# A change to a kernel

A Trainium2 kernel in raw Bass. Each change is traced through the code before it is run; then its result is given, and at the end why.

## The inputs

The reference program's inputs, by name, type and shape:

~~~text
x: float32 [1250, 512]
src: int32 [41250]
dst: int32 [41250]
edge_attr_8: float32 [41250, 8]
L0_gnn_ln_g: float32 [512]
L0_gnn_ln_b: float32 [512]
L0_gnn_Wq: float32 [512, 512]
L0_gnn_bq: float32 [512]
L0_gnn_Wk: float32 [512, 512]
L0_gnn_bk: float32 [512]
L0_gnn_Wv: float32 [512, 512]
L0_gnn_bv: float32 [512]
L0_gnn_W1: float32 [512, 512]
L0_gnn_b1: float32 [512]
L0_gnn_W2: float32 [512, 512]
L0_gnn_b2: float32 [512]
L0_mix_Wq: float32 [512, 512]
L0_mix_bq: float32 [512]
L0_mix_Wk: float32 [512, 512]
L0_mix_bk: float32 [512]
L0_mix_Wv: float32 [512, 512]
L0_mix_bv: float32 [512]
L0_mix_Wp: float32 [512, 512]
L0_mix_bp: float32 [512]
~~~

## The kernel

This version passes the check below. Parts that the changes do not touch are left out, as marked.

~~~python
import concourse.bass as bass
from concourse import mybir
from contextlib import ExitStack
F32 = mybir.dt.float32
BF16 = mybir.dt.bfloat16
I32 = mybir.dt.int32
U32 = mybir.dt.uint32
ALU = mybir.AluOpType
ACT = mybir.ActivationFunctionType
AX = mybir.AxisListType
N, D, H = 1250, 512, 8
HD = D // H
E = 41250
P = 128
NT = 10
NP = NT * P
LAST = N - (NT - 1) * P
# ... lines 18 to 20 left out
SCALE = HD ** -0.5
# ... lines 22 to 27 left out
HALO = 65
WIN = HALO + CJ
RING = 11
X = 110
COLS = N + X
CELLS = NP * COLS
FAR = 4.0e6
EMPTY = 1.2345678
BIG = 2.0 ** 126
FLOOR = -9.0e37
SLOTS = 16
AHEAD = tuple(57 * k + 85 for k in range(NCH))
EDGE = tuple(min(a, N) for a in AHEAD[:-1]) + (COLS,)
PARTS = tuple(-(-(b - a) // 57) for a, b in zip((0,) + EDGE, EDGE))
GROUPS = ((0, 512), (512, 512), (1024, COLS - 1024))
READY = (10, 19, 22)
NW = 3 * NT
NU = NW * 4
# ... lines 46 to 51 stand in the diff
    return PIECES[j][1] * P
def blocks(g):
    d0, n = GROUPS[g]
    return ((0, P, 8), (P, LAST, 9), (N - d0, X, None)) if g == 2 else tuple((i * P, P, d0 // P + i) for i in range(4))
def emptied(k):
    return 16 * sum(PARTS[k % 4:k + 1:4])
class Count:
    def __init__(self, eng, sem):
        self.eng, self.sem, self.n = eng, sem, 0
    def inc(self, instruction):
        instruction.then_inc(self.sem, 1)
        self.n += 1
    def link(self, instruction):
        self.inc(instruction)
        self.eng.wait_ge(self.sem, self.n)
TAU = []
for _j, (_t0, _n) in enumerate(PIECES):
    TAU += [("x", _j, k) for k in range(KC)]
# ... lines 70 to 84 left out
def gps_layer(nc, x, src, dst, w_edge, ln_g, ln_b, Wq, bq, Wk, bk, Wv, bv, W1, b1, W2, b2,
              mWq, mbq, mWk, mbk, mWv, mbv, mWp, mbp, out):
    ctx = ExitStack()
    with ctx:
        ctx.enter_context(nc.allow_non_contiguous_dma(reason="columns of biases; rows of edges"))
        def sb(name, shape, dt=F32):
            return ctx.enter_context(nc.sbuf_tensor(name, shape, dt))
        def sem(name):
            return ctx.enter_context(nc.semaphore(name))
# ... lines 94 to 96 left out
        kv_rows = dram("kv_rows", [N, 2 * D])
        q_rows = dram("q_rows", [NP, D])
        state = dram("state", [NP, SW])
        XRES = sb("XRES", [P, NT, D])
        KT = sb("KT", [P, KC, N])
# ... lines 102 to 114 left out
        iota = sb("iota", [P, P])
# ... lines 116 to 122 left out
        eps_c = sb("eps_c", [P, 1])
        MV = sb("MV", [P, NT, 2])
        stat = sb("stat", [P, 6])
        sq = sb("sq", [P, 2, NT])
        r1 = sb("r1", [P, NT])
        r2 = sb("r2", [P, NT])
        v2 = sb("v2", [P, NT])
        shift = sb("shift", [P, NT])
        gain = sb("gain", [P, NT])
        viol = sb("viol", [QL, 12])
        flag = sb("flag", [1, 1], I32)
        top = sb("top", [QL, 2, SLOTS])
        e_idx = sb("e_idx", [QL, SLOTS], U32)
        w_idx = sb("w_idx", [QL, SLOTS], U32)
        wx = sb("wx", [QL, SLOTS, H])
        xd = sb("xd", [X, NT], U32)
        MX = [sb(f"MX{g}", [P, NT, H]) for g in range(3)]
        DG = [sb(f"DG{g}", [P, NT, H]) for g in range(3)]
        den = sb("den", [P, NT, H])
        nmx = sb("nmx", [P, 4, 2])
# ... lines 143 to 155 stand in the diff
        slot = [ar(2048 * i, 2048).rearrange("p (k n) -> p k n", k=KC) for i in range(4)]
        xnT = ar(8192, 5120).rearrange("p (k n) -> p k n", k=KC)
        x2T = [ar(13312 + 2048 * i, 2048).rearrange("p (k n) -> p k n", k=KC) for i in range(2)]
        ta = ar(17408, 2048).rearrange("p (t d) -> p t d", t=4)
        stg = [ar(19520 + 512 * i, 512) for i in range(2)]
        KM = [ar(13312 + 512 * i, 512) for i in range(2)]
        VM = [ar(14336 + 520 * i, 520).rearrange("p (h c) -> p h c", h=H) for i in range(2)]
        zK = ar(19520, 512)
        eK = ar(20032, 512)
        eQ = [ar(17408 + 1024 * i, 512) for i in range(2)]
        rQ = [ar(17920 + 1024 * i, 512) for i in range(2)]
        valT = ar(8192, 2048).rearrange("p (k n) -> p k n", k=KC)
        W1T = ar(10240, 2048).rearrange("p (k n) -> p k n", k=KC)
        rec = [ar(13312 + 512 * i, 512) for i in range(2)]
        sWq, sWk, sWv, sMq = slot
        sMk, sMv, sMp, sW1 = slot[0], slot[1], slot[2], slot[3]
        sW2, W12 = slot[0], slot[1]
        kvBD = ar(12288, 512).rearrange("p (k n) -> p k n", k=KC)
        ksBD = ar(12800, 512).rearrange("p (k n) -> p k n", k=KC)
        iota_i = ar(20544, 330).bitcast(I32)
# ... lines 176 to 186 left out
        cell = QMN[0:QL, 4660:4990].rearrange("p (k j) -> p k j", k=NCH)
        oneslot = QMN[0:QL, 0:SLOTS * X].rearrange("p (s x) -> p s x", s=SLOTS)
        oc1 = QMN[0:QL, 4000:4160].rearrange("p (c s) -> p c s", c=NT)
        cum = QMN[0:QL, 4160:4320].rearrange("p (c s) -> p c s", c=NT)
        slm = QMN[0:QL, 4320:4480].rearrange("p (c s) -> p c s", c=NT)
        dmx = QMN[0:QL, 4480:4640].rearrange("p (c s) -> p c s", c=NT)
        tot = QMN[0:QL, 3040:3050]
        adj = QMN[0:QL, 3056:3066]
        sW = V[0:QL, 0:4, :].rearrange("p t d -> p (t d)")[:, 0:NCH * WIN].bitcast(I32).rearrange("p (k w) -> p k w", w=WIN)
        dW = V[0:QL, 4:8, :].rearrange("p t d -> p (t d)")[:, 0:NCH * WIN].bitcast(I32).rearrange("p (k w) -> p k w", w=WIN)
        dwin = KT[0:QL, 0:2, :].rearrange("p k n -> p (k n)")[:, 0:NCH * WIN].rearrange("p (k w) -> p k w", w=WIN)
        dtmp = KT[0:QL, 2:4, :].rearrange("p k n -> p (k n)")[:, 0:330].rearrange("p (k j) -> p k j", k=NCH)
        wchk = QT[0:QL, :, :].rearrange("p k n -> p (k n)")[:, 0:330 * H].rearrange("p (t h) -> p t h", h=H)
        PT = [[ar(1024 * i + 512 * hh, 512) for hh in range(2)] for i in range(2)]
        Wt = [ar(15392, 4096).rearrange("p (d h) -> p d h", h=H), ar(4096, 4096).rearrange("p (d h) -> p d h", h=H)]
        ws = [[ar(8192 + 1024 * i + 512 * hh, 512) for hh in range(2)] for i in range(2)]
        KVx = [ar(10240 + 1024 * i, 1024) for i in range(3)]
# ... lines 204 to 212 stand in the diff
        g_q = ar(11492, 512)
        g_kv = ar(12004, 1024, QL)
        g_st = ar(13028, SW)
        g_r = ar(13556, D + H, QL)
        g_b = ar(14076, H * QL, QL).rearrange("p (h e) -> p h e", h=H)
        g_pen = ar(15076, QL, QL)
        g_eq = ar(15201, QL, QL)
        g_of, g_last = ar(15326, 1, QL), ar(15327, 1, QL)
        g_sc, g_ws, g_tm, g_mn = (ar(15328 + 8 * i, H, QL) for i in range(4))
        g_df, g_ex = (ar(15360 + 16 * i, 16, QL) for i in range(2))
        g_prod = ar(19520, 512)
        g_new = ar(20032, SW, QL)
        g_o, g_d, g_wi = (ar(20560 + i, 1, QL).bitcast(U32) for i in range(3))
        g_rec = ar(20563, H)
        g_init = ar(20571, SW)
        bank = [ctx.enter_context(nc.psum_tensor(f"bank{i}", [P, 512], F32)) for i in range(8)]
        s_const = sem("consts_ready")
# ... lines 230 to 264 left out
        s_xn = sem("normed")
# ... lines 266 to 288 left out
        s_nm = sem("shift_ready")
        s_exp = sem("exp_ready")
        s_t = sem("probs_transposed")
        s_ea = sem("even_probs_ready")
        s_ed = sem("odd_probs_ready")
        s_pv = sem("values_summed")
        s_vfa = sem("first_values_kept")
        s_vfd = sem("values_merged")
        s_df = sem("shift_change_ready")
        s_fo = sem("shift_factor_ready")
        s_r = sem("inverse_ready")
        s_fp = sem("factor_spread")
        s_fd = sem("factor_taken")
        s_rp = sem("inverse_spread")
        s_tb = sem("valuesT_ready")
        s_y = sem("y_ready")
        s_yd = sem("y_taken")
# ... lines 306 to 312 stand in the diff
        s_g1 = sem("general_edges_taken")
        s_gg = sem("general_rows_gathered")
        s_gp = sem("general_products_ready")
        s_g2 = sem("general_weighted")
        s_g3 = sem("general_shifted")
        s_ga = sem("general_exp_ready")
        s_g4 = sem("general_weights_ready")
        s_g5 = sem("general_state_ready")
        s_gw = sem("general_state_stored")
        s_gf = sem("general_state_loaded")
        s_g6 = sem("general_values_ready")
        s_g7 = sem("general_added")
        s_gd = sem("general_dve_chain")
        s_kxp = sem("loser_k_transposed")
        s_kxe = sem("loser_k_ready")
        block = ctx.enter_context(nc.Block())
        wv = lambda a: a.rearrange("(k p) n -> p k n", p=P)
# ... lines 330 to 341 left out
        def _(sp):
            tabz = w_tab.rearrange("(p r c) h -> p r (c h)", p=P, r=NT)
            wq = w_edge.rearrange("(k q j) h -> k q j h", k=NCH, q=QL)
            def load_edges():
                for a, to in ((src, sW), (dst, dW)):
                    sp.dma_start(to[:, 1:NCH, :], view(a, CE - HALO, ((CJ, QL), (CE, NCH - 1), (1, WIN)))).then_inc(s_edges, 16)
                    sp.dma_start(to[5:QL, 0, :], view(a, 5 * CJ - HALO, ((CJ, QL - 5), (1, WIN)))).then_inc(s_edges, 16)
                sp.wait_ge(s_pad, 1)
                for a, to in ((src, sW), (dst, dW)):
                    for q in range(5):
                        sp.dma_start(to[q:q + 1, 0, HALO - CJ * q:WIN], view(a, 0, ((1, 1), (1, CJ * (q + 1))))).then_inc(s_edges, 16)
            def empty(k):
                if k == 0:
                    sp.wait_ge(s_zt, 1)
                if k >= 4:
                    sp.wait_ge(s_empty[k % 4], emptied(k - 4))
# ... lines 358 to 360 left out
                for i in range(parts):
                    b, m = a * H + n // parts * i, n // parts
                    sp.dma_start(tabz[:, :, b:b + m], ztile[:, 0:m].unsqueeze(1).to_broadcast([P, NT, m])).then_inc(s_empty[k % 4], 16)
            def load_weights_of_edges(k):
                if k >= RING:
                    scattered(sp, k - RING + 1)
                sp.dma_start(pay[:, k % RING, :, :], wq[k]).then_inc(s_pay[k % 4], 16)
# ... lines 368 to 370 left out
            sp.dma_start(sWq, wv(Wq)).then_inc(s_w4[0], 16)
            load_weights_of_edges(1)
            empty(1)
            sp.dma_start(wchk, w_edge.rearrange("(p t) h -> p t h", p=QL)).then_inc(s_chk, 16)
            sp.dma_start(sWk, wv(Wk)).then_inc(s_w4[1], 16)
# ... lines 376 to 378 left out
            sp.dma_start(sWv, wv(Wv)).then_inc(s_w4[2], 16)
            empty(3)
            sp.dma_start(sMq, wv(mWq)).then_inc(s_w4[3], 16)
            for k in range(4, NCH):
                sp.wait_ge(s_pay[k % 4], 16 * (k // 4))
                load_weights_of_edges(k)
                empty(k)
            tabw = w_tab.rearrange("(t p c) h -> t p (c h)", p=P, c=COLS)
            def load_tile(w):
                g, c = w // NT, w % NT
                d0, n = GROUPS[g]
                if c == 0:
                    scattered(sp, READY[g])
                    if g == 2:
                        sp.wait_ge(s_xs, 16 * SLOTS)
                if w == 0:
                    sp.wait_ge(s_kv, NT)
                    sp.wait_ge(s_qm, 3 * KC)
                if w == 1:
                    sp.wait_ge(s_pr, len(PROJ))
# ... lines 399 to 420 stand in the diff
            pool.memset(ident[:, :], 0.0).then_inc(s_const, 1)
            pool.memset(tri[:, :], 1.0).then_inc(s_const, 1)
            pool.memset(ones[:, :], 1.0).then_inc(s_const, 1)
            pool.memset(eps_c[:, :], EPS).then_inc(s_const, 1)
            pool.iota(iota_i[:, :], [[1250, 330]], base=1, channel_multiplier=0).then_inc(s_const, 1)
            pool.wait_ge(s_const, 5)
            pool.affine_select(out=ident[:, :], in_=ident[:, :], compare_op=ALU.not_equal, fill=1.0,
                               base=0, pattern=[[-1, P]], channel_multiplier=1).then_inc(s_const, 1)
            pool.affine_select(out=tri[:, :], in_=tri[:, :], compare_op=ALU.is_gt, fill=0.0,
                               base=0, pattern=[[1, QL]], channel_multiplier=-1).then_inc(s_const, 1)
            pool.tensor_copy(steps1250[:, :], iota_i[:, :]).then_inc(s_const, 1)
            pool.wait_ge(s_const, 8)
            pool.iota(iota_i[:, 0:P], [[1, P]], base=0, channel_multiplier=0).then_inc(s_const, 1)
            pool.iota(iota_i[:, P:P + NCH], [[57, NCH]], base=85, channel_multiplier=0).then_inc(s_const, 1)
            pool.iota(iota_i[:, 200:201], [[1, 1]], base=0, channel_multiplier=CJ).then_inc(s_const, 1)
            pool.wait_ge(s_const, 11)
            pool.tensor_copy(iota[:, :], iota_i[:, 0:P]).then_inc(s_const, 1)
# ... lines 438 to 459 left out
            def general():
                pool.wait_ge(s_g0, 1)
                pool.dma_start(state.rearrange("(t p) c -> p t c", p=P), g_init.unsqueeze(1).to_broadcast([P, NT, SW])).then_inc(s_gw, 16)
# ... lines 463 to 476 left out
                with pool.Fori(0, GT) as i:
                    pc.n = i * 2 + 1
                    wait_apart(s_g1, i + 1)
                    pool.indirect_dma_start(out=g_q[0:QL, :], out_offset=None, in_=q_rows,
                                            in_offset=bass.IndirectOffsetOnAxis(ap=g_o, axis=0),
                                            bounds_check=N - 1, oob_is_err=False).then_inc(s_gg, 16)
                    pool.indirect_dma_start(out=g_kv, out_offset=None, in_=kv_rows,
                                            in_offset=bass.IndirectOffsetOnAxis(ap=g_d, axis=0),
                                            bounds_check=N - 1, oob_is_err=False).then_inc(s_gg, 16)
                    pool.indirect_dma_start(out=g_st[0:QL, :], out_offset=None, in_=state,
                                            in_offset=bass.IndirectOffsetOnAxis(ap=g_o, axis=0),
                                            bounds_check=N - 1, oob_is_err=False).then_inc(s_gg, 16)
# ... lines 489 to 509 left out
            for c in range(NT):
                if c >= 3:
                    pool.wait_ge(s_pv, 4 * (2 * NT + c - 2))
                pool.indirect_dma_start(out=KVx[c % 3][0:X, :], out_offset=None, in_=kv_rows,
                                        in_offset=bass.IndirectOffsetOnAxis(ap=xd[:, c:c + 1], axis=0),
                                        bounds_check=N - 1, oob_is_err=False).then_inc(s_kvx[c % 3], 16)
        @block.scalar
        def _(act):
            ch = Count(act, s_a)
            act.wait_ge(s_xpad, 1)
            for j, (t0, n) in enumerate(PIECES):
                full = n if j < 2 else n - 1
                act.dma_start(XRES[:, t0:t0 + full, :], x[t0 * P:(t0 + full) * P, :].rearrange("(t p) d -> p t d", p=P)).then_inc(s_x[j], 16)
                if j == 2:
                    act.dma_start(XRES[0:LAST, NT - 1, :], x[(NT - 1) * P:N, :]).then_inc(s_x[j], 16)
# ... lines 525 to 529 left out
            def roots(j):
                t0, n = PIECES[j]
                act.wait_ge(s_mvr, t0 + n)
                act.activation(sq[:, 0, t0:t0 + n], MV[:, t0:t0 + n, 1], ACT.Sqrt, bias=eps_c[:, :]).then_inc(s_sq1, 1)
                act.wait_ge(s_v2, j + 1)
                act.activation(sq[:, 1, t0:t0 + n], v2[:, t0:t0 + n], ACT.Sqrt, bias=eps_c[:, :]).then_inc(s_sq2, 1)
            def residual(j):
                t0, n = PIECES[j]
                for t in range(t0, t0 + n):
                    act.wait_ge(s_xn, t + 1)
                    act.activation(XRES[:, t, :], XRES[:, t, :], ACT.Identity, bias=shift[:, t:t + 1], scale=gain[:, t:t + 1]).then_inc(s_res, 1)
# ... lines 541 to 550 left out
            def take_q(j):
                t0, n = PIECES[j]
                for m in range(KC):
# ... lines 554 to 557 left out
                    act.activation(QT[:, m, t0 * P:(t0 + n) * P], bank[2 + r % 4][:, 0:n * P], ACT.Identity,
                                   bias=qbias[:, m:m + 1], scale=SCALE).then_inc(s_pf[r % 4], 1)
            def k_rows(t):
                tau = TAU_OF["k", t]
                r = rows_of(t)
# ... lines 563 to 593 left out
            def mix_q(j):
                t0, n = PIECES[j]
                for m in range(KC):
# ... lines 597 to 601 left out
                    act.activation(eQ[i % 2][:, 0:n * P], bank[2 + r % 4][:, 0:n * P], ACT.Relu, bias=mqneg[:, m:m + 1], scale=-1.0).then_inc(s_mqn, 1)
                    act.activation(rQ[i % 2][:, 0:n * P], bank[2 + r % 4][:, 0:n * P], ACT.Relu, bias=cols[:, 4, m:m + 1]).then_inc(s_pf[r % 4], 1)
                    act.wait_ge(s_mqn, i + 1)
                    act.activation(eQ[i % 2][:, 0:n * P], eQ[i % 2][:, 0:n * P], ACT.Exp, scale=-1.0).then_inc(s_mqe, 1)
# ... lines 606 to 636 left out
            def exps(u):
# ... lines 638 to 640 left out
                act.wait_ge(s_nm, u + 1)
                for hh in range(2):
                    act.activation(ws[u % 2][hh][:, 0:n], ws[u % 2][hh][:, 0:n], ACT.Exp, bias=nmx[:, u % 4, hh:hh + 1],
                                   accum_out=DG[g][:, c, 2 * p + hh:2 * p + hh + 1]).then_inc(s_exp, 1)
            def even_probs(u):
                g = u // 4 // NT
                nb = len(blocks(g))
                act.wait_ge(s_t, 2 * u + 1)
                if u >= 2:
                    act.wait_ge(s_pv, u - 1)
                act.activation(PT[u % 2][0][:, 0:nb * P], bank[2][:, 0:nb * P], ACT.Copy).then_inc(s_ea, 1)
            def keep(w):
                act.wait_ge(s_pv, 4 * w + 4)
                act.activation(num[:, w, :], bank[4 + w % 2][:, :], ACT.Copy).then_inc(s_vfa, 1)
            def change(w):
                act.wait_ge(s_df, w - NT + 1)
                act.activation(fo[:, w % 2, :], df[:, w % 2, :], ACT.Exp).then_inc(s_fo, 1)
# ... lines 658 to 666 stand in the diff
                    even_probs(u - 1)
                if u < NU:
                    exps(u)
                if p == 0 and NT < w <= NW:
                    change(w - 1)
                if p == 2 and 1 <= w <= NT:
# ... lines 673 to 680 stand in the diff
            def spread(j):
                t0, n = PIECES[j]
                pe.wait_ge(s_r2, j + 1)
                if j:
                    pe.wait_ge(s_r2b, j)
                for i in range(n):
                    last = mm(bank[6][:, i * P:(i + 1) * P], r2[:, t0 + i:t0 + i + 1].to_broadcast([P, P]), ident[:, :], start=True, stop=True)
                last.then_inc(s_r2p, 1)
            def take(tau):
                if tau >= 2:
                    pe.wait_ge(s_ta, tau - 1)
            def transpose_x(j):
                t0, n = PIECES[j]
                pe.wait_ge(s_xn, t0 + n)
                for k in range(KC):
                    tau = TAU_OF["x", j, k]
                    take(tau)
# ... lines 698 to 705 left out
            def fold(i):
# ... lines 707 to 716 left out
                else:
                    for k in range(KC):
                        last = mm(bank[7][:, :], cols[:, 1, k:k + 1].to_broadcast([P, P]), w[:, k, :], start=(k == 0), stop=(k == KC - 1))
# ... lines 720 to 732 left out
            def k_rows(t):
                tau = TAU_OF["k", t]
                r = rows_of(t)
# ... lines 736 to 758 left out
            def losers():
# ... lines 760 to 763 left out
                for s in range(SLOTS):
                    last = mm(bank[7][0:X, 32:32 + NT], oneslot[:, s, :], dmx[:, :, s], start=(s == 0), stop=(s == SLOTS - 1))
# ... lines 766 to 771 left out
            def kv_sum(t):
                r = rows_of(t)
# ... lines 774 to 810 left out
            for k in range(KC):
                last = mm(b[:, :], cols[:, 5, k:k + 1].to_broadcast([P, P]), sW2[:, k, :], start=(k == 0), stop=(k == KC - 1))
# ... lines 813 to 827 left out
            def general():
# ... lines 829 to 835 left out
                with pe.Fori(0, GT) as i:
                    pe.wait_ge(s_g1, i + 1)
                    mm(bank[0][0:QL, 0:QL], g_of.to_broadcast([QL, QL]), ident[0:QL, 0:QL], start=True, stop=True).then_inc(s_gp, 1)
                    pe.wait_ge(s_g2, i + 1)
                    for h in range(H):
                        last = mm(bank[1 + h // 4][0:QL, (h % 4) * QL:(h % 4 + 1) * QL], g_ws[:, h:h + 1].to_broadcast([QL, QL]), ident[0:QL, 0:QL], start=True, stop=True)
# ... lines 842 to 862 left out
            def scores(u):
# ... lines 864 to 874 left out
                m = min(n, N - d0)
# ... lines 876 to 909 left out
            def spread_heads(f, done):
                for p in range(KC):
                    for hh in range(2):
                        last = mm(bank[7][64 * hh:64 * hh + 64, p * P:(p + 1) * P], f[:, 2 * p + hh:2 * p + hh + 1].to_broadcast([P, HD]), ident[:, :],
                                  start=True, stop=True)
                last.then_inc(done, 1)
            def factor(w):
                if 2 * NT - 2 <= w < NW - 2:
                    pe.wait_ge(s_kxe, w - 2 * NT + 3)
                elif w >= NW - 2:
                    pe.wait_ge(s_yd, w - 2 * NT)
# ... lines 921 to 933 left out
            def loser_k(c):
                pe.wait_ge(s_kvx[c % 3], 16 * (c // 3 + 1))
                pe.wait_ge(s_fd, min(NT - 2 + c, NT))
                if c >= 3:
                    pe.wait_ge(s_yd, c - 2)
                for k in range(KC):
                    last = nc.tensor.transpose(bank[7][:, k * X:(k + 1) * X], KVx[c % 3][0:X, k * P:(k + 1) * P], ident[0:X, 0:X])
                last.then_inc(s_kxp, 1)
            for u in range(NU + 6):
# ... lines 943 to 949 left out
                if p == 1 and NT < w <= NW:
                    factor(w - 1)
                if p == 2 and 2 * NT < w <= NW:
                    inverse(w - 1)
                if p == 3 and 2 * NT < w <= NW:
                    ffn(w - 1 - 2 * NT)
                if p == 0 and 2 * NT - 1 <= w < NW - 1:
                    loser_k(w + 1 - 2 * NT)
        @block.vector
        def _(dve):
# ... lines 960 to 963 left out
            v.memset(XRES[96:P, NT - 1, :], 0.0).then_inc(s_xpad, 1)
# ... lines 965 to 969 left out
            v.scalar_tensor_tensor(out=key, in0=sW, scalar=float(N), in1=dW, op0=ALU.mult, op1=ALU.add)
            v.tensor_copy(dwin, dW)
            ch.link(v.scalar_tensor_tensor(out=cell, in0=oc[:, :, :], scalar=float(COLS), in1=dc[:, :, :], op0=ALU.mult, op1=ALU.add))
            def detect(k):
                span = view(key, key.offset + k * WIN + 1, (key.ap[0], (1, CJ), (1, HALO - 1)))
                ch.link(v.tensor_tensor(same, span, key[:, k, HALO:WIN].unsqueeze(2).to_broadcast([QL, CJ, HALO - 1]), ALU.is_equal))
                ch.link(v.tensor_reduce(loser[:, k, :], same, AX.X, ALU.max))
                ch.link(v.scalar_tensor_tensor(out=loser[:, k, :], in0=dc[:, k, :], scalar=float(AHEAD[k]), in1=loser[:, k, :], op0=ALU.is_ge, op1=ALU.max))
                v.scalar_tensor_tensor(out=idx[:, k, :], in0=loser[:, k, :], scalar=FAR, in1=cell[:, k, :], op0=ALU.mult, op1=ALU.add).then_inc(s_idx, 1)
            def checks():
                dve.wait_ge(s_const, 14)
                ch.link(v.tensor_tensor(dtmp, dwin[:, :, HALO:WIN], dwin[:, :, HALO - 1:WIN - 1], ALU.is_lt))
                ch.link(v.tensor_reduce(viol[:, 1:2], dtmp, AX.XY, ALU.max))
                ch.link(v.tensor_tensor(dtmp, dwin[:, :, HALO:WIN], dwin[:, :, 0:CJ], ALU.is_equal))
                ch.link(v.tensor_reduce(viol[:, 2:3], dtmp, AX.XY, ALU.max))
                ch.link(v.tensor_tensor(dtmp, dc[:, :, :], limits[0:QL, :].unsqueeze(2).to_broadcast([QL, NCH, CJ]), ALU.is_ge))
                ch.link(v.tensor_reduce(viol[:, 3:4], dtmp, AX.XY, ALU.max))
                for i in range(2):
                    ch.link(v.tensor_reduce(viol[:, 4 + i:5 + i], dc[:, READY[i]:NCH, :], AX.XY, ALU.min))
                    ch.link(v.tensor_scalar(viol[:, 4 + i:5 + i], viol[:, 4 + i:5 + i], float(GROUPS[i + 1][0]), None, ALU.is_lt))
                dve.wait_ge(s_chk, 16)
                ch.link(v.tensor_scalar(zeq[:, :, :].rearrange("p k j -> p (k j)"), wchk[:, :, 0], EMPTY, None, ALU.is_equal))
                ch.link(v.tensor_reduce(viol[:, 6:7], zeq, AX.XY, ALU.max))
            def moments(j):
                t0, n = PIECES[j]
                dve.wait_ge(s_x[j], 32 if j == 2 else 16)
                for t in range(t0, t0 + n):
                    ch.link(v.bn_stats(stat[:, :], XRES[:, t, :]))
                    ch.inc(v.bn_aggr(MV[:, t, :], stat[:, :]))
# ... lines 999 to 1002 left out
                ch.link(v.reciprocal(r1[:, a:b], sq[:, 0, a:b]))
# ... lines 1004 to 1007 left out
            def normed(j):
                t0, n = PIECES[j]
                if j:
                    dve.wait_ge(s_tt, TAU_OF["x", j - 1, KC - 1] + 1)
                for i in range(n):
                    t = t0 + i
                    v.tensor_scalar(ta[:, i, :], XRES[:, t, :], MV[:, t, 0:1], r1[:, t:t + 1], ALU.subtract, ALU.mult).then_inc(s_xn, 1)
                dve.wait_ge(s_sq2, j + 1)
                v.reciprocal(r2[:, t0:t0 + n], sq[:, 1, t0:t0 + n]).then_inc(s_r2, 1)
# ... lines 1017 to 1039 left out
            def take_k(j, m):
                t0, n = PIECES[j]
                a, b = t0 * P, min((t0 + n) * P, N)
# ... lines 1043 to 1053 left out
            normed(0)
# ... lines 1055 to 1057 left out
            normed(1)
# ... lines 1059 to 1073 left out
            normed(2)
# ... lines 1075 to 1087 left out
            def whole(out_, in_, less, per):
                ch.link(v.tensor_scalar(out_, in_, -less, 1.0 / per, ALU.add, ALU.mult))
                ch.link(v.tensor_scalar(out_, out_, RNE, None, ALU.add))
                ch.link(v.tensor_scalar(out_, out_, RNE, None, ALU.subtract))
# ... lines 1092 to 1098 left out
            ch.link(v.tensor_reduce(viol[:, 7:8], flat(loser), AX.X, ALU.add))
            ch.link(v.tensor_scalar(viol[:, 7:8], viol[:, 7:8], float(SLOTS), None, ALU.is_gt))
            ok, rest, pf, dl, ol, tc_, chn, ei, sl, bad = (lists[:, i, :] for i in range(10))
            ch.link(v.tensor_scalar(ok, top[:, 0, :], 0.5, None, ALU.is_gt))
            ch.link(v.tensor_scalar(bad, ok, -1.0, -FAR, ALU.add, ALU.mult))
            ch.link(v.tensor_scalar(rest, top[:, 0, :], -1.0, None, ALU.add))
            whole(pf, rest, (N - 1) / 2, N)
            ch.link(v.scalar_tensor_tensor(out=dl, in0=pf, scalar=-float(N), in1=rest, op0=ALU.mult, op1=ALU.add))
            ch.link(v.tensor_scalar(rest, top[:, 1, :], -1.0, None, ALU.add))
            ch.link(v.scalar_tensor_tensor(out=ol, in0=pf, scalar=-float(N), in1=rest, op0=ALU.mult, op1=ALU.add))
# ... lines 1109 to 1113 left out
            ch.link(v.tensor_tensor(oc1, tc_.unsqueeze(1).to_broadcast([QL, NT, SLOTS]), iota[0:QL, 0:NT].unsqueeze(2).to_broadcast([QL, NT, SLOTS]), ALU.is_equal))
            ch.link(v.tensor_tensor(oc1, oc1, ok.unsqueeze(1).to_broadcast([QL, NT, SLOTS]), ALU.mult))
            ch.link(v.tensor_tensor_scan(flat(cum), flat(oc1), ones[:, 0:1].to_broadcast([QL, NT * SLOTS]), 0.0, ALU.add, ALU.mult))
            v.tensor_reduce(tot, oc1, AX.X, ALU.add).then_inc(s_tot, 1)
            dve.wait_ge(s_tot, 1)
            ch.link(v.tensor_tensor(adj, tot, cum[:, :, SLOTS - 1], ALU.subtract))
            ch.link(v.tensor_tensor(dmx, oc1, dl.unsqueeze(1).to_broadcast([QL, NT, SLOTS]), ALU.mult))
            dve.wait_ge(s_base, 1)
            ch.link(v.tensor_tensor(adj, bank[7][0:QL, 0:NT], adj, ALU.add))
            ch.link(v.tensor_reduce(viol[:, 8:9], bank[7][0:QL, 16:16 + NT], AX.X, ALU.max))
            ch.link(v.tensor_scalar(viol[:, 8:9], viol[:, 8:9], float(X), None, ALU.is_gt))
            ch.link(v.tensor_tensor(slm, cum, adj.unsqueeze(2).to_broadcast([QL, NT, SLOTS]), ALU.add))
            ch.link(v.tensor_tensor(slm, slm, oc1, ALU.mult))
            ch.link(v.tensor_reduce(sl, slm.rearrange("p c s -> p s c"), AX.X, ALU.add))
            ch.link(v.tensor_scalar(sl, sl, -1.0, None, ALU.add))
            ch.link(v.scalar_tensor_tensor(out=rest, in0=ol, scalar=float(COLS), in1=sl, op0=ALU.mult, op1=ALU.add))
            ch.link(v.tensor_scalar(rest, rest, float(N), None, ALU.add))
            v.tensor_tensor(w_idx[:, :], rest, bad, ALU.add).then_inc(s_lists, 1)
            v.tensor_tensor(oneslot, sl.unsqueeze(2).to_broadcast([QL, SLOTS, X]), iota[0:QL, 0:X].unsqueeze(1).to_broadcast([QL, SLOTS, X]), ALU.is_equal).then_inc(s_hot, 1)
            v.tensor_reduce(viol[:, 0:1], viol[:, 1:9], AX.X, ALU.max).then_inc(s_viol, 1)
            dve.wait_ge(s_xdp, 1)
            v.tensor_copy(xd[:, :], bank[7][0:X, 32:32 + NT]).then_inc(s_xd, 1)
# ... lines 1136 to 1169 left out
            for b in range(2):
                got = bank[6 + b][:, 0:4 * HV].rearrange("p (k c) -> p k c", k=2)
                for a in range(2):
                    q = slice(64 * a, 64 * a + 64)
                    v.tensor_copy(kvBD[q, 2 * b:2 * b + 2, 64 * a:64 * a + 64], got[q, :, HV * a:HV * a + HD])
                    last = v.tensor_copy(ksBD[q, 2 * b:2 * b + 2, 64 * a:64 * a + 64], got[q, :, HV * a + HD:HV * a + HV].to_broadcast([64, 2, HD]))
# ... lines 1176 to 1183 left out
            for t in range(NT):
                last = v.tensor_tensor(XRES[:, t, :], XRES[:, t, :], bias_row[0][:, :], ALU.add)
            ch.link(last)
            for j, (t0, n) in enumerate(PIECES):
                if j:
                    dve.wait_ge(s_pr, PROJ_OF["my", t0 - 1] + 1)
                for k in range(KC):
                    ra, rb = PROJ_OF["ma", j, k], PROJ_OF["mb", j, k]
                    dve.wait_ge(s_pr, rb + 1)
                    v.reciprocal(rec[k % 2][:, 0:n * P], bank[2 + rb % 4][:, 0:n * P]).then_inc(s_pf[rb % 4], 1)
                    taken(dve, ("mb", j, k))
                    v.tensor_tensor(valT[:, k, 0:n * P], bank[2 + ra % 4][:, 0:n * P], rec[k % 2][:, 0:n * P], ALU.mult).then_inc(s_pf[ra % 4], 1)
                for t in range(t0, t0 + n):
                    r = PROJ_OF["my", t]
                    dve.wait_ge(s_pr, r + 1)
                    v.tensor_tensor(XRES[:, t, :], bank[2 + r % 4][:, :], XRES[:, t, :], ALU.add).then_inc(s_pf[r % 4], 1)
            def general():
                gc = Count(dve, s_gd)
                heads = lambda a: a.rearrange("p (h d) -> p h d", h=H)
                over = lambda a: a.unsqueeze(2).to_broadcast([QL, H, HD])
# ... lines 1204 to 1213 left out
                with dve.Fori(0, GT) as i:
# ... lines 1215 to 1220 left out
                    gc.link(v.tensor_scalar(g_eq, bank[0][0:QL, 0:QL], g_of, None, ALU.is_equal))
                    v.tensor_scalar(g_pen, g_eq, -1.0, BIG, ALU.add, ALU.mult)
                    gc.link(v.tensor_tensor(g_prod[0:QL, 0:QL], g_eq, tri[:, :], ALU.mult))
                    gc.link(v.tensor_reduce(g_last, g_prod[0:QL, 0:QL], AX.X, ALU.max))
# ... lines 1225 to 1227 left out
                    gc.link(v.tensor_reduce(g_sc, heads(g_prod[0:QL, :]), AX.X, ALU.add))
# ... lines 1229 to 1231 left out
                    for b in range(2):
                        gc.link(v.tensor_tensor(g_b[:, 4 * b:4 * b + 4, :], bank[1 + b][0:QL, 0:4 * QL].rearrange("p (h e) -> p h e", h=4),
                                                g_pen.unsqueeze(1).to_broadcast([QL, 4, QL]), ALU.add))
                    gc.link(v.tensor_reduce(g_tm, g_b, AX.X, ALU.max))
                    gc.link(v.tensor_tensor(g_mn, g_st[0:QL, 0:H], g_tm, ALU.max))
                    v.tensor_tensor(g_df[:, 0:H], g_st[0:QL, 0:H], g_mn, ALU.subtract)
                    v.tensor_tensor(g_df[:, H:2 * H], g_ws, g_mn, ALU.subtract).then_inc(s_g3, 1)
# ... lines 1239 to 1243 left out
                    dve.wait_ge(s_gp, i * 3 + (NT + 3))
                    gc.link(v.tensor_tensor(g_new[:, H:2 * H], bank[4][0:QL, 0:H], g_new[:, H:2 * H], ALU.add))
                    gc.link(v.tensor_tensor(g_new[:, 2 * H:SW], bank[3][0:QL, :], g_new[:, 2 * H:SW], ALU.add))
                    v.tensor_copy(g_new[:, 0:H], g_mn).then_inc(s_g5, 1)
                gc.n = GT * per
                for c in range(NT):
                    dve.wait_ge(s_gf, 16 * c + 16)
                    gc.link(v.tensor_scalar(g_rec, g_st[:, H:2 * H], 1e-16, None, ALU.add))
                    gc.link(v.reciprocal(g_rec, g_rec))
                    if c:
                        dve.wait_ge(s_gp, NT + 3 * GT + 2 * c)
                    v.tensor_tensor(heads(g_prod), heads(g_st[:, 2 * H:SW]), g_rec.unsqueeze(2).to_broadcast([P, H, HD]), ALU.mult).then_inc(s_g6, 1)
                    dve.wait_ge(s_gp, NT + 3 * GT + 2 * c + 2)
                    v.tensor_tensor(XRES[:, c, :], bank[1][:, :], XRES[:, c, :], ALU.add).then_inc(s_g7, 1)
                for k in range(KC):
                    last = v.memset(W12[:, k, :], 0.0)
                gc.link(last)
# ... lines 1261 to 1269 stand in the diff
                if w >= 2:
                    dve.wait_ge(s_s, 8 * (w - 1))
                v.tensor_scalar(pen[w % 2][:, 0:n], Wt[w % 2][:, 0:n, 0], EMPTY, -BIG, ALU.is_equal, ALU.mult).then_inc(s_pen, 1)
            def weighted(u):
                w, p = u // 4, u % 4
                g, c = w // NT, w % NT
                n = GROUPS[g][1]
                if u >= 2:
                    dve.wait_ge(s_t, 2 * u - 2)
                for hh in range(2):
                    h = 2 * p + hh
                    dve.wait_ge(s_s, 2 * u + hh + 1)
                    v.tensor_tensor_reduce(out=ws[u % 2][hh][:, 0:n], in0=bank[SB[(2 * u + hh) % 3]][:, 0:n], in1=Wt[w % 2][:, 0:n, h],
                                           scale=1.0, scalar=MX[g - 1][:, c, h:h + 1] if g else FLOOR, op0=ALU.mult, op1=ALU.max,
                                           accum_out=MX[g][:, c, h:h + 1]).then_inc(s_ttr, 1)
                dve.wait_ge(s_ttr, 2 * u + 2)
                v.tensor_scalar(nmx[:, u % 4, :], MX[g][:, c, 2 * p:2 * p + 2], -1.0, None, ALU.mult).then_inc(s_nm, 1)
# ... lines 1287 to 1292 left out
            def change(w):
# ... lines 1294 to 1296 left out
                v.tensor_tensor(df[:, w % 2, :], MX[g - 1][:, c, :], MX[g][:, c, :], ALU.subtract).then_inc(s_df, 1)
            def merge(w):
# ... lines 1299 to 1303 left out
                ch.link(v.tensor_tensor(den[:, c, :], den[:, c, :], DG[g][:, c, :], ALU.add))
                if g == 2:
                    ch.link(v.tensor_scalar(den[:, c, :], den[:, c, :], 1e-16, None, ALU.add))
                    v.reciprocal(rd[:, w % 2, :], den[:, c, :]).then_inc(s_r, 1)
                to = tm if g == 2 else num[:, c, :]
                dve.wait_ge(s_fp, w - NT + 1)
                if g == 1:
                    dve.wait_ge(s_vfa, c + 1)
                v.tensor_tensor(to, bank[7][:, :], num[:, c, :], ALU.mult).then_inc(s_fd, 1)
                dve.wait_ge(s_fd, w - NT + 1)
                dve.wait_ge(s_pv, 4 * w + 4)
                v.tensor_tensor(to, bank[4 + w % 2][:, :], to, ALU.add).then_inc(s_vfd, 1)
                dve.wait_ge(s_vfd, w - NT + 1)
            def scaled(c):
                dve.wait_ge(s_rp, c + 1)
                if c:
                    dve.wait_ge(s_y, c)
# ... lines 1321 to 1368 stand in the diff
                if u < NU:
                    weighted(u)
                if 1 <= u <= NU:
                    odd_probs(u - 1)
                if p == 0 and NT < w <= NW:
                    change(w - 1)
                if p == 1 and NT < w <= NW:
                    merge(w - 1)
                if p == 2 and 2 * NT < w <= NW:
                    scaled(w - 1 - 2 * NT)
                if p == 2 and w < NW - 1:
# ... lines 1380 to 1387 stand in the diff
_OUTS = [((N, D), 'float32')]
def kernel(**inputs):
    import numpy as _np
    import concourse.bacc as _bacc
    from concourse import mybir as _mybir
    from concourse.bass_utils import run_bass_kernel_spmd as _run
    nc = _bacc.Bacc("TRN2", target_bir_lowering=False, num_devices=1)
    arrays, args = {}, []
    for name in _INS:
        a = _np.ascontiguousarray(inputs[name])
        arrays[f"in_{name}_dram"] = a
        args.append(nc.dram_tensor(f"in_{name}_dram", a.shape, _mybir.dt.from_np(a.dtype), kind="ExternalInput").ap())
    for i, (shape, dtype) in enumerate(_OUTS):
        dt = _mybir.dt.from_np(_np.dtype(dtype))
        args.append(nc.dram_tensor(f"out_{i}_dram", shape, dt, kind="ExternalOutput").ap())
    gps_layer(nc, *args)
    r = _run(nc, [arrays], core_ids=[0])
    got = tuple(r.results[0][f"out_{i}_dram"] for i in range(len(_OUTS)))
    return got[0]
~~~

## The check

Each version is built for the chip and then run in the instruction-level simulator with its race detector on. The run must end, and the outputs must be finite and agree with the reference within bounds. A version can fail by a data race, a semaphore race, a deadlock, NaN or inf, wrong values, a read of memory that it has not written, or a refusal by the build. The simulator fills memory that was never written with NaN and refuses most reads of bytes that still belong to an earlier tile.

## Change 1, to the kernel above

~~~diff
--- before.py
+++ after.py
@@ -46,6 +46,7 @@
 GT = E // QL
 SW = D + 2 * H
 SB = (0, 1, 6)
+FIN = ((0, 8), (8, 2))
 def rows_of(t):
     return LAST if t == NT - 1 else P
 def cols_of(j):
@@ -143,13 +144,10 @@
         fo = sb("fo", [P, 2, H])
         df = sb("df", [P, 2, H])
         rd = sb("rd", [P, 2, H])
-        hot = sb("hot", [P, 48])
-        down16 = sb("down16", [P, 48])
-        dig = sb("dig", [P, 16])
-        di = sb("di", [P, 8], I32)
-        lmv = sb("lmv", [P, 2])
+        down16 = sb("down16", [P, 16])
         lstat = sb("lstat", [P, 6])
-        lr = sb("lr", [P, 2])
+        lmv = sb("lmv", [P, NT, 2])
+        lr = sb("lr", [P, 4, NT])
         idle = sb("idle", [1, 2])
         def ar(a, n, parts=P):
             return AR[0:parts, a:a + n]
@@ -204,9 +202,11 @@
         KTx = [ar(13312 + 440 * i, 440).rearrange("p (k n) -> p k n", k=KC) for i in range(2)]
         pen = [ar(14192 + 256 * i, 256).bitcast(BF16) for i in range(2)]
         tb = ar(14704, 512)
-        xt = ar(19520, 512)
         tm = ar(20032, 512)
-        yo = [ar(20544, 512), ar(21056, 512)]
+        y51 = ar(20544, 408).rearrange("p (t c) -> p t c", t=8)
+        hot = ar(20960, 384).rearrange("p (t c) -> p t c", t=8)
+        dig = ar(21344, 96).rearrange("p (t c) -> p t c", t=8)
+        di = ar(21440, 96).bitcast(I32).rearrange("p (t c) -> p t c", t=8)
         g_src = ar(8192, GT, QL).bitcast(I32)
         g_dst = ar(8522, GT, QL).bitcast(I32)
         g_w = ar(8852, GT * H, QL)
@@ -306,7 +306,9 @@
         s_var = sem("var_ready")
         s_sqr = sem("root_ready")
         s_fin = sem("final_ready")
-        s_out = [sem(f"out_stored{i}") for i in range(2)]
+        s_out = sem("out_stored")
+        s_lg = sem("final_gain_ready")
+        s_o = sem("final_normed")
         s_g0 = sem("general_rows_ready")
         s_gl = sem("general_edges_loaded")
         s_gq = sem("general_q_stored")
@@ -399,22 +401,22 @@
                 if w >= 2:
                     sp.wait_ge(s_ttr, 8 * (w - 1))
                 sp.dma_start(Wt[w % 2][:, 0:n, :].rearrange("p d h -> p (d h)"), tabw[c, :, d0 * H:(d0 + n) * H]).then_inc(s_wl[w % 2], 16)
-            def store(c):
-                sp.wait_ge(s_fin, c + 1)
-                r = rows_of(c)
-                sp.dma_start(out[c * P:c * P + r, :], yo[c % 2][0:r, :]).then_inc(s_out[c % 2], 16)
+            def store(b):
+                sp.wait_ge(s_fin, b + 1)
+                c0, n = FIN[b]
+                if b:
+                    sp.dma_start(out[(NT - 1) * P:N, :], XRES[0:LAST, NT - 1, :]).then_inc(s_out, 16)
+                    n -= 1
+                sp.dma_start(out[c0 * P:(c0 + n) * P, :].rearrange("(t p) d -> p t d", p=P), XRES[:, c0:c0 + n, :]).then_inc(s_out, 16)
             sp.wait_ge(s_flag, 1)
             with sp.If(sp.value_load(flag[0:1, 0:1], min_val=0, max_val=P) > 0):
                 scattered(sp, NCH - 1)
                 sp.wait_ge(s_xs, 16 * SLOTS)
             for w in range(NW):
                 load_tile(w)
-                if w >= 23:
-                    store(w - 23)
-            for c in range(7, NT):
-                store(c)
-            for i in range(2):
-                sp.wait_ge(s_out[i], 16 * NT // 2)
+            for b in range(2):
+                store(b)
+            sp.wait_ge(s_out, 48)
         @block.gpsimd
         def _(pool):
             pool.memset(ztile[:, :], EMPTY).then_inc(s_zt, 1)
@@ -658,9 +660,14 @@
             def loser_k(c):
                 act.wait_ge(s_kxp, c + 1)
                 act.activation(KTx[c % 2][:, :, :].rearrange("p k n -> p (k n)"), bank[7][:, 0:KC * X], ACT.Copy).then_inc(s_kxe, 1)
-            def root(c):
-                act.wait_ge(s_var, c + 1)
-                act.activation(lr[:, 0:1], lmv[:, 1:2], ACT.Sqrt, bias=eps_c[:, :]).then_inc(s_sqr, 1)
+            def root(b):
+                c0, n = FIN[b]
+                act.wait_ge(s_var, c0 + n)
+                act.activation(lr[:, 0, c0:c0 + n], lmv[:, c0:c0 + n, 1], ACT.Sqrt, bias=eps_c[:, :]).then_inc(s_sqr, 1)
+            def normed(b):
+                act.wait_ge(s_lg, b + 1)
+                for c in range(FIN[b][0], FIN[b][0] + FIN[b][1]):
+                    act.activation(XRES[:, c, :], XRES[:, c, :], ACT.Identity, bias=lr[:, 3, c:c + 1], scale=lr[:, 2, c:c + 1]).then_inc(s_o, 1)
             for u in range(NU + 8):
                 w, p = u // 4, u % 4
                 if 1 <= u <= NU:
@@ -673,8 +680,10 @@
                     keep(w - 1)
                 if p == 0 and 2 * NT - 1 <= w < NW - 1:
                     loser_k(w + 1 - 2 * NT)
-                if p == 0 and w >= 2 * NT + 2:
-                    root(w - 2 - 2 * NT)
+                if p == 0 and w in (NW - 1, NW + 1):
+                    root(w // NW)
+                if p == 2 and w == NW - 1 or p == 0 and w == NW + 1:
+                    normed(w // NW)
         @block.tensor
         def _(pe):
             mm = nc.tensor.matmul
@@ -1261,9 +1270,7 @@
             dve.wait_ge(s_flag, 1)
             with dve.If(dve.value_load(flag[0:1, 0:1], min_val=0, max_val=P) > 0):
                 general()
-            ch.link(v.tensor_scalar(down16[:, 0:16], iota[:, 0:16], 16.0, -1.0, ALU.subtract, ALU.mult))
-            ch.link(v.tensor_copy(down16[:, 16:32], down16[:, 0:16]))
-            ch.link(v.tensor_copy(down16[:, 32:48], down16[:, 0:16]))
+            ch.link(v.tensor_scalar(down16[:, :], iota[:, 0:16], 16.0, -1.0, ALU.subtract, ALU.mult))
             def mask(w):
                 n = GROUPS[w // NT][1]
                 dve.wait_ge(s_wl[w % 2], 16 * (w // 2 + 1))
@@ -1321,48 +1328,52 @@
                 v.tensor_tensor(tb, bank[7][:, :], tm, ALU.mult).then_inc(s_tb, 1)
             def added(c):
                 dve.wait_ge(s_y, c + 1)
-                v.tensor_tensor(xt, bank[7][:, :], XRES[:, c, :], ALU.add).then_inc(s_yd, 1)
+                v.tensor_tensor(XRES[:, c, :], bank[7][:, :], XRES[:, c, :], ALU.add).then_inc(s_yd, 1)
                 dve.wait_ge(s_yd, c + 1)
-                ch.link(v.bn_stats(lstat[:, :], xt))
-                v.bn_aggr(lmv[:, :], lstat[:, :]).then_inc(s_var, 1)
-                dve.wait_ge(s_var, c + 1)
-            def final(c):
-                dve.wait_ge(s_sqr, c + 1)
-                ch.link(v.reciprocal(lr[:, 1:2], lr[:, 0:1]))
-                if c >= 2:
-                    dve.wait_ge(s_out[c % 2], 16 * (c // 2))
-                y = yo[c % 2]
-                ch.link(v.tensor_scalar(y, xt, lmv[:, 0:1], lr[:, 1:2], ALU.subtract, ALU.mult))
-                ch.link(v.tensor_scalar(hot[:, :], y[:, 64:112], 0.5, None, ALU.is_gt))
-                ch.link(v.tensor_tensor(hot[:, :], hot[:, :], down16[:, :], ALU.mult))
-                ch.link(v.tensor_reduce(dig[:, 0:3], hot[:, :].rearrange("p (a b) -> p a b", b=16), AX.X, ALU.max))
-                ch.link(v.tensor_scalar(dig[:, 3:6], dig[:, 0:3], 0.0, None, ALU.is_gt))
-                ch.link(v.tensor_scalar(dig[:, 0:3], dig[:, 0:3], 16.0, -1.0, ALU.subtract, ALU.mult))
-                ch.link(v.tensor_tensor(dig[:, 0:3], dig[:, 0:3], dig[:, 3:6], ALU.mult))
-                ch.link(v.scalar_tensor_tensor(out=dig[:, 6:7], in0=dig[:, 1:2], scalar=16.0, in1=dig[:, 0:1], op0=ALU.mult, op1=ALU.add))
-                ch.link(v.tensor_copy(di[:, 0:1], dig[:, 6:7]))
-                ch.link(v.tensor_copy(di[:, 1:2], dig[:, 2:3]))
-                ch.link(v.tensor_tensor(di[:, 2:3], di[:, 0:1], di[:, 1:2], ALU.logical_shift_left))
-                ch.link(v.tensor_scalar(di[:, 2:3], di[:, 2:3], 255, None, ALU.bitwise_and))
-                ch.link(v.tensor_tensor(di[:, 3:4], di[:, 0:1], di[:, 1:2], ALU.logical_shift_right))
-                ch.link(v.tensor_copy(dig[:, 7:9], di[:, 2:4]))
-                ch.link(v.tensor_scalar(dig[:, 9:11], y[:, 39:41], 0.5, None, ALU.is_gt))
-                ch.link(v.tensor_scalar(dig[:, 11:12], y[:, 0:1], 0.5, None, ALU.is_gt))
-                ch.link(v.tensor_tensor(dig[:, 9:11], dig[:, 9:11], dig[:, 11:12].to_broadcast([P, 2]), ALU.mult))
-                ch.link(v.tensor_tensor(dig[:, 12:13], dig[:, 9:10], dig[:, 10:11], ALU.mult))
-                ch.link(v.tensor_tensor(dig[:, 10:11], dig[:, 10:11], dig[:, 12:13], ALU.subtract))
-                ch.link(v.tensor_tensor(dig[:, 12:14], dig[:, 7:9], dig[:, 9:11], ALU.mult))
-                ch.link(v.tensor_tensor(dig[:, 14:15], dig[:, 12:13], dig[:, 13:14], ALU.add))
-                ch.link(v.tensor_copy(di[:, 4:5], dig[:, 14:15]))
-                ch.link(v.tensor_scalar(di[:, 5:6], di[:, 4:5], 15, None, ALU.bitwise_and))
-                ch.link(v.tensor_scalar(di[:, 6:7], di[:, 4:5], 4, None, ALU.logical_shift_right))
-                ch.link(v.tensor_copy(dig[:, 12:14], di[:, 5:7]))
-                ch.link(v.tensor_tensor(dig[:, 15:16], dig[:, 9:10], dig[:, 10:11], ALU.add))
-                ch.link(v.tensor_scalar(dig[:, 15:16], dig[:, 15:16], 2.0, None, ALU.mult))
-                for a in range(2):
-                    ch.link(v.tensor_scalar(hot[:, 16 * a:16 * a + 16], iota[:, 0:16], dig[:, 12 + a:13 + a], dig[:, 15:16], ALU.is_equal, ALU.mult))
-                ch.link(v.tensor_tensor(y[:, 128:160], y[:, 128:160], hot[:, 0:32], ALU.add))
-                v.tensor_tensor(y, y, xt, ALU.add).then_inc(s_fin, 1)
+                ch.link(v.bn_stats(lstat[:, :], XRES[:, c, :]))
+                v.bn_aggr(lmv[:, c, :], lstat[:, :]).then_inc(s_var, 1)
+            def digits(b):
+                c0, n = FIN[b]
+                t = slice(c0, c0 + n)
+                dve.wait_ge(s_sqr, b + 1)
+                y, ht, dg, dn = y51[:, 0:n, :], hot[:, 0:n, :], dig[:, 0:n, :], di[:, 0:n, :]
+                mean = lambda m: lmv[:, t, 0:1].to_broadcast([P, n, m])
+                v.tensor_tensor(y[:, :, 0:48], XRES[:, t, 64:112], mean(48), ALU.subtract)
+                v.tensor_tensor(y[:, :, 48:49], XRES[:, t, 0:1], mean(1), ALU.subtract)
+                v.tensor_tensor(y[:, :, 49:51], XRES[:, t, 39:41], mean(2), ALU.subtract)
+                ch.link(v.reciprocal(lr[:, 1, t], lr[:, 0, t]))
+                v.tensor_scalar(lr[:, 2, t], lr[:, 1, t], 1.0, None, ALU.add)
+                v.scalar_tensor_tensor(out=lr[:, 3, t], in0=lmv[:, t, 0], scalar=-1.0, in1=lr[:, 1, t], op0=ALU.mult, op1=ALU.mult).then_inc(s_lg, 1)
+                ch.link(v.tensor_tensor(y, y, lr[:, 1, t].unsqueeze(2).to_broadcast([P, n, 51]), ALU.mult))
+                v.tensor_scalar(dg[:, :, 3:6], y[:, :, 48:51], 0.5, None, ALU.is_gt)
+                ch.link(v.tensor_scalar(ht, y[:, :, 0:48], 0.5, None, ALU.is_gt))
+                v.tensor_tensor(dg[:, :, 6:8], dg[:, :, 4:6], dg[:, :, 3:4].to_broadcast([P, n, 2]), ALU.mult)
+                four = lambda a: a.rearrange("p t (a b) -> p t a b", b=16)
+                ch.link(v.tensor_tensor(four(ht), four(ht), down16[:, :].unsqueeze(1).unsqueeze(1).to_broadcast([P, n, 3, 16]), ALU.mult))
+                v.tensor_tensor(dg[:, :, 8:9], dg[:, :, 6:7], dg[:, :, 7:8], ALU.mult)
+                ch.link(v.tensor_reduce(dg[:, :, 0:3], four(ht), AX.X, ALU.max))
+                v.tensor_tensor(dg[:, :, 7:8], dg[:, :, 7:8], dg[:, :, 8:9], ALU.subtract)
+                ch.link(v.tensor_scalar(dn[:, :, 0:3], dg[:, :, 0:3], 16.0, -1.0, ALU.subtract, ALU.mult))
+                v.tensor_tensor(dg[:, :, 8:9], dg[:, :, 6:7], dg[:, :, 7:8], ALU.add)
+                ch.link(v.tensor_scalar(dn[:, :, 0:3], dn[:, :, 0:3], 15, None, ALU.bitwise_and))
+                v.tensor_scalar(dg[:, :, 8:9], dg[:, :, 8:9], 2.0, None, ALU.mult)
+                ch.link(v.tensor_scalar(dn[:, :, 1:2], dn[:, :, 1:2], 4, None, ALU.logical_shift_left))
+                ch.link(v.tensor_tensor(dn[:, :, 3:4], dn[:, :, 0:1], dn[:, :, 1:2], ALU.bitwise_or))
+                ch.link(v.tensor_tensor(dn[:, :, 4:5], dn[:, :, 3:4], dn[:, :, 2:3], ALU.logical_shift_left))
+                v.tensor_tensor(dn[:, :, 5:6], dn[:, :, 3:4], dn[:, :, 2:3], ALU.logical_shift_right)
+                ch.link(v.tensor_scalar(dn[:, :, 4:5], dn[:, :, 4:5], 255, None, ALU.bitwise_and))
+                ch.link(v.tensor_copy(dg[:, :, 9:11], dn[:, :, 4:6]))
+                ch.link(v.tensor_tensor(dg[:, :, 9:11], dg[:, :, 9:11], dg[:, :, 6:8], ALU.mult))
+                ch.link(v.tensor_tensor(dn[:, :, 6:7], dg[:, :, 9:10], dg[:, :, 10:11], ALU.add))
+                v.tensor_scalar(dn[:, :, 7:8], dn[:, :, 6:7], 15, None, ALU.bitwise_and)
+                ch.link(v.tensor_scalar(dn[:, :, 8:9], dn[:, :, 6:7], 4, None, ALU.logical_shift_right))
+                ch.link(v.tensor_copy(dg[:, :, 9:11], dn[:, :, 7:9]))
+                hb = ht[:, :, 0:32].rearrange("p t (a b) -> p t a b", b=16)
+                ch.link(v.tensor_tensor(hb, iota[:, 0:16].unsqueeze(1).unsqueeze(1).to_broadcast([P, n, 2, 16]),
+                                        dg[:, :, 9:11].unsqueeze(3).to_broadcast([P, n, 2, 16]), ALU.is_equal))
+                ch.link(v.tensor_tensor(ht[:, :, 0:32], ht[:, :, 0:32], dg[:, :, 8:9].to_broadcast([P, n, 32]), ALU.mult))
+                dve.wait_ge(s_o, c0 + n)
+                v.tensor_tensor(XRES[:, t, 128:160], XRES[:, t, 128:160], ht[:, :, 0:32], ALU.add).then_inc(s_fin, 1)
             mask(0)
             for u in range(NU + 8):
                 w, p = u // 4, u % 4
@@ -1380,8 +1391,8 @@
                     mask(w + 1)
                 if p == 3 and 2 * NT < w <= NW:
                     added(w - 1 - 2 * NT)
-                if p == 0 and w >= 2 * NT + 2:
-                    final(w - 2 - 2 * NT)
+                if p == 1 and w in (NW - 1, NW + 1):
+                    digits(w // NW)
 _INS = ['x', 'src', 'dst', 'edge_attr_8', 'L0_gnn_ln_g', 'L0_gnn_ln_b', 'L0_gnn_Wq', 'L0_gnn_bq', 'L0_gnn_Wk', 'L0_gnn_bk',
         'L0_gnn_Wv', 'L0_gnn_bv', 'L0_gnn_W1', 'L0_gnn_b1', 'L0_gnn_W2', 'L0_gnn_b2', 'L0_mix_Wq', 'L0_mix_bq',
         'L0_mix_Wk', 'L0_mix_bk', 'L0_mix_Wv', 'L0_mix_bv', 'L0_mix_Wp', 'L0_mix_bp']
~~~

### Trace

**Step 1. Hunks in order.**
- Constants: `FIN = ((0, 8), (8, 2))`, two batches of tiles.
- SBUF: `hot`, `dig`, `di` leave their own tensors; `down16` shrinks to [P, 16]; `lmv` becomes [P, NT, 2]; `lr` becomes [P, 4, NT].
- AR views: `xt` and `yo` go; `y51` (20544, 408), `hot` (20960, 384), `dig` (21344, 96), `di` (21440, 96) arrive.
- Semaphores: one `s_out`; new `s_lg` and `s_o`.
- SP: `store(b)` per batch from XRES, after all `load_tile` calls; final wait is 48.
- ACT: `root(b)` per batch, new `normed(b)` writing XRES; new places in the loop.
- DVE prologue: only one `down16` instruction.
- DVE: `added` writes XRES in place; `digits(b)` replaces `final(c)`.
- DVE loop: `digits` at `p == 1 and w in (NW - 1, NW + 1)`.

**Step 2. Space and views.** `y51` ends at 20952, `hot` at 21344, `dig` at 21440, `di` at 21536. The removed `yo[1]` ended at 21568, so the views stay inside AR and do not overlap one another. `tm` ends at 20544, exactly where `y51` begins. `hot` is 8 x 48 = 384 and `y51` is 8 x 51 = 408, so the rearranges fit. The named tensors grow by about 100 bytes per partition at most, while the old `hot`, `dig` and `di` are freed. Space is no concern.

**Step 3. Stores.** `store(0)` covers tiles 0 to 7 in one DMA. `store(1)` first sends rows 1152 to 1249 from `XRES[0:LAST, NT - 1, :]` with LAST = 98, then sets n = 1 and sends tile 8. That is 3 DMAs x 16 = 48, which meets `sp.wait_ge(s_out, 48)` only when all have landed. Batch 1 leaves no row out and stores no padding row.

**Step 4. Statistics in `added`.** Is the removed `dve.wait_ge(s_var, c + 1)` needed? `bn_aggr` now writes its own column `lmv[:, c, :]`. Its consumers are `root(b)`, which waits `s_var` to c0 + n (8, then 10), and `digits(b)`, which waits `s_sqr` from that root. `lstat` is rewritten by the next tile on the same DVE queue, with `s_yd` and `s_y` waits in between. The Trainium skill says VectorE is strict FIFO, but that same-engine reads after writes need a wait; here the read of fresh `lmv` goes through ACT's root, so the value is ordered.

**Step 5. XRES in place.** Does DVE's first read in `digits` clash with ACT's `normed`? The three `subtract` instructions read XRES at 64:112, 0:1 and 39:41 and precede the linked reciprocal; `normed` waits `s_lg`, raised by a later DVE instruction. The gain `lr[:, 2, t]` is issued before the `s_lg` carrier on the same FIFO. The last DVE add into 128:160 waits `s_o` to c0 + n, that is 8, then 10. The data is ordered as long as those waits can be met.

**Step 6. Loop positions.** NT = 10, NW = 30, NU = 120, and both ACT and DVE run u = 0 to 127. `added(c)` runs at p = 3 with w = 21 to 30, so tiles 0 to 7 are done by w = 28, p = 3, which is u = 115.
- ACT `root(0)`: w = 29, p = 0, u = 116.
- DVE `digits(0)`: w = 29, p = 1, u = 117.
- ACT `normed(0)`: w = 29, p = 2, u = 118.
- ACT `root(1)` and `normed(1)`: w = 31, p = 0, u = 124.
- DVE `digits(1)`: w = 31, p = 1, u = 125.

`w // NW` gives 0 for 29 and 1 for 31, so the batch numbers are right.

**Step 7. Can `s_o` reach 8 while DVE is inside `digits(0)`?** The DVE body at u = 117 is `weighted(117)`, `odd_probs(116)`, `merge(28)`, then `digits(0)`. Near its end it has `dve.wait_ge(s_o, c0 + n)`, that is `s_o >= 8`. Nothing after this on the DVE queue is issued until it passes.

`s_o` is raised only by `normed`, and `normed(0)` stands at the end of ACT's body for u = 118. Before it in the same body are `even_probs(117)` and `if u < NU: exps(u)`; 118 < 120, so `exps(118)` runs. It begins, among its printed lines, with `act.wait_ge(s_nm, u + 1)`, which is `s_nm >= 119`.

**Step 8. Who raises `s_nm`?** `weighted(u)` ends in `.then_inc(s_nm, 1)`, once per u. After `weighted(0)` to `weighted(117)` it stands at 118. The 119th increment is in `weighted(118)`, the first call of DVE's body for u = 118, which follows `digits(0)` on the same queue. So:
- DVE waits in `digits(0)` for `s_o >= 8`, with `s_nm` at 118;
- ACT waits in `exps(118)` for `s_nm >= 119`, with `s_o` at 0.

Each increment lies behind the other engine's wait. Neither queue can skip ahead, since the waits are instructions in each engine's own stream and the Trainium skill describes ACT and DVE as strict FIFO.

**Step 9. Is there an escape?** Could an omitted line raise `s_nm` elsewhere? The wait value u + 1 pairs exactly with one increment per u and protects `nmx[:, u % 4, hh:hh + 1]`, which for u = 118 is written by `weighted(118)` itself. The printed lines show no other source. Could `digits(0)` sit later than u = 117 in DVE? `p == 1 and w in (NW - 1, NW + 1)` fixes it at 117, and `weighted(u)` comes first only for the same u. Could `normed(0)` precede `exps(118)`? The diff places its condition after `exps(u)`, `keep`, `loser_k` and `root` in the loop body. The cycle stays.

**Step 10. The second batch, for comparison.** At u = 124 and 125, u >= NU, so neither `exps` nor `weighted` runs. ACT's `normed(1)` waits `s_lg >= 2`, raised by `digits(1)` after `s_sqr >= 2`, raised by `root(1)` just before. Then `s_o` reaches 10. This batch would close; only batch 0, set among live softmax units, does not.

**Step 11. Remaining operands.** The new int32 shifts, AND and OR work on int32 views; the four-dimensional views are [P, n, 3, 16] and [P, n, 2, 16]. All operands are SBUF and start at partition 0, so no quadrant mismatch arises. The Trainium skill gives raw-bit mode as exact for these operations. Nothing here suggests a refusal.

**Step 12. Weighing.** The data order around XRES, `lmv` and `lr` holds, and the space and store counts agree. The circular wait between `digits(0)` on DVE and `exps(118)` ahead of `normed(0)` on ACT depends on no timing: it is met on every schedule, before either store is issued. The forecast is that the run stops with DVE at `s_o >= 8` and ACT at `s_nm >= 119`.

Verdict before the run: it deadlocks (chance of passing: 3 in 100).

### Result

The version deadlocked.

~~~text
DeadlockException: Deadlock detected!
simulate(): machine quiescent with 38 timeline(s) still parked — deadlock:
  core 0 I-10016: parked on SemWait { wait: SyncWait { sync_type: semaphore, id: 207, ant_name: Some("final_normed"), wait_mode: sem_ge_imm, wait_value: Some(8), wait_reg: None }, receive_overhead_ns: 7 }
  core 0 I-10141: parked on SemWait { wait: SyncWait { sync_type: semaphore, id: 96, ant_name: Some("barrier_Pool_Activation_PE_DVE_SP_gather"), wait_mode: sem_ge_imm, wait_value: Some(4), wait_reg: None }, receive_overhead_ns: 8 }
  core 0 I-263: parked on SemWait { wait: SyncWait { sync_type: semaphore, id: 204, ant_name: Some("final_ready"), wait_mode: sem_ge_imm, wait_value: Some(1), wait_reg: None }, receive_overhead_ns: 0 }
  core 0 I-2726: parked on SemWait { wait: SyncWait { sync_type: semaphore, id: 185, ant_name: Some("shift_ready"), wait_mode: sem_ge_imm, wait_value: Some(119), wait_reg: None }, receive_overhead_ns: 8 }
[cut]
~~~

## Trying a fix

Steps 7 and 8 found it: `final_normed` at 8 is `digits(0)`'s wait, `shift_ready` at 119 is `exps(118)`'s, and `final_ready` at 1 is `store(0)`. The list is cut. `normed(0)` must precede `exps(118)`; one place earlier suffices, and batch 1 needs nothing.

~~~diff
--- before.py
+++ after.py
@@ -683,5 +683,5 @@
                 if p == 0 and w in (NW - 1, NW + 1):
                     root(w // NW)
-                if p == 2 and w == NW - 1 or p == 0 and w == NW + 1:
+                if p == 1 and w == NW - 1 or p == 0 and w == NW + 1:
                     normed(w // NW)
         @block.tensor
~~~

At u = 117, `exps(117)` needs `s_nm >= 118`, raised by `weighted(117)` ahead of `digits(0)`. ACT then waits for `s_lg`, which `digits(0)` raises before its wait on `s_o`; `root(0)` ran at u = 116. No count or space changes. The risk is that `merge(28)`, through left-out tensor-engine lines, needs ACT's body 118, which is unlikely, or that the digit arithmetic, never checked to the end, hides a second fault. Chance of passing: 85 in 100.

The patched version passed the check.

The run confirms that, with the first `normed` at `p == 1`, every wait is met and the outputs agree; the patched version was not run on a chip. The patch cures the fault. In the cause, "`normed(0)` must precede `exps(118)`" is too strong: the vector engine's `s_o` wait and last add could instead move behind `weighted(118)`, which by the printed lines also opens the cycle. In the patched version ACT waits for `s_lg` before `exps(118)`.

## Why change 1 failed

The deciding rule comes from the code's program order and wait values, and from a Trainium skill page, "TensorE: Matmul & The Clock Gate": the scalar and vector queues are strict FIFO. By that a chip would hang too; no chip was run. Before the change, `final(c)` waited for `root(c)`, which follows `exps(u)` in the body of the same u, and `weighted(u)` stood ahead of `final(c)`.

The trace in hindsight. Steps 7 and 8 decided it, and the message bears them out. Step 9's search for an escape could not see the omitted lines, including those ahead of the `s_nm` wait in `exps`; the message settles that doubt by parking exactly there. Step 11's reading that the new operands are legal is borne out by the patched version, which keeps those operations. So is step 10's reading that the second batch closes: the patch leaves that batch at u = 124 and 125, and the run ended.

To carry over. When a change adds a wait on another engine's result, find the place in that engine's program where the result is produced and check that neither it nor anything queued before it needs, directly or through a third engine, an increment issued behind the new wait.
